# A change to a kernel

A Trainium2 kernel in raw Bass. Each change is traced through the code before it is run; then its result is given, and at the end why.

## The inputs

From the reference program:

~~~python
kernel_name = 'mk_decoder_preln_d1_seqx_r8_1f55f2'
~~~

The reference program's inputs, by name, type and shape:

~~~text
x: float32 [4, 256, 256]
ctx_512: float32 [4, 1601, 64]
L0_attn_wq: float32 [2048, 256]
L0_attn_wk: float32 [512, 256]
L0_attn_wv: float32 [512, 256]
L0_attn_wo: float32 [256, 2048]
L0_xattn_Wq: float32 [256, 256]
L0_xattn_Wkv_expand: float32 [512, 64]
L0_xattn_Wout: float32 [256, 256]
L0_ffn_w_gate: float32 [256, 1024]
L0_ffn_w_up: float32 [256, 1024]
L0_ffn_w_down: float32 [1024, 256]
~~~

## The kernel

This version passes the check below. Parts that the changes do not touch are left out, as marked.

~~~python
from contextlib import ExitStack
import numpy as np
import concourse.bass as bass
from concourse import mybir
ALU = mybir.AluOpType
ACT = mybir.ActivationFunctionType
AX = mybir.AxisListType
F32 = mybir.dt.float32
F32R = mybir.dt.float32r
BF16 = mybir.dt.bfloat16
P = 128
B, S, D = 4, 256, 256
KT = D // P
TT = S // P
H, KV, HD = 32, 8, 64
R = H // KV
HALF = HD // 2
WIN = 32
QB = 32
NQB = S // QB
WK = QB + WIN
PAIRS = KV // 2
GROUPS = KV // 4
QG = GROUPS * R
RG = QG + GROUPS
XH, XD, L = 16, 16, 64
HG = XH * XD // P
HPT = P // XD
XU0, XU1 = 4, 8
XU = XU0 + XU1
WCHUNKS = 8
# ... lines 32 to 37 stand in the diff
EARLY_SPLIT = 2
FF = 1024
FC = FF // (4 * P)
EPS = 1e-5
MASKED = -1.0e37
LAG_T, LAG_V = 3, 4
V_BLOCKS = 16 * 2 * 2 * (P // QB)
V_SECOND = V_BLOCKS - 2 * 16
ND = 4
NPT = 4
HEAD = 3
LATE_AT = (2, 4)
LAST_FILL = (13, 15)
X_FILL = {1: 0, 3: 1, 5: 2, 7: 3, 9: 4, 12: 5}
OUT0_AT = 10
IDLE_UNITS = {13: 1, 14: 1}
IDLE = {"scores": 2, "values": 1, "transposes": 1, "gates": 1, "ranks": 3, "last": 1}
HELD_AT = 2
# ... lines 56 to 63 stand in the diff
FFN_USES = [f"{w}{c}{j}" for c in range(FC) for j in range(2) for w in ("gate", "up")]
ORDER = [(u, None, k) for u, k in NEXT_USES]
ORDER += [(u, b, k) for b in range(B) for u, k in USES
          if (b + 1 < B or u not in dict(NEXT_USES)) and (b or u != "v1")]
ORDER = [("v1", 0, k) if u == "late" and b == 0 else (u, b, k) for u, b, k in ORDER]
HELD = B - 2
LAST_USES = [("up10", 1), ("wo0", 0), ("wo1", 0), ("ln20", 2), ("xq0", 1), ("late", 1), ("ln21", 0), ("xq1", 0), ("spread0", 0),
             ("spread1", 2), ("out0", 2), ("out1", 2), ("ln3", 0), ("down", 1)]
ORDER = [o for o in ORDER if o[1] != B - 1 and o[:2] != ("down", HELD)]
ORDER += [(u, HELD if u == "up10" else B - 1, k) for u, k in LAST_USES]
PLACE = {(u, b): (k, sum(o[2] == k for o in ORDER[:n])) for n, (u, b, k) in enumerate(ORDER)}
FFN_ORDER = [(u, b) for b in range(B) for u in FFN_USES if not (b == HELD and u.endswith(("10", "11")))]
n = FFN_ORDER.index((FFN_USES[0], B - 1))
FFN_BANKS = [(o, i % NF) for i, o in enumerate(FFN_ORDER[:n])]
FFN_BANKS += [(("gate10", HELD), 0), (("gate11", HELD), 1), (("up11", HELD), 2)]
FFN_BANKS += [(o, i % NF) for i, o in enumerate(FFN_ORDER[n:])]
FFN_PLACE = {o: (NM + k, sum(l == k for _, l in FFN_BANKS[:i])) for i, (o, k) in enumerate(FFN_BANKS)}
# ... lines 81 to 87 left out
def build(nc, x, ctxT, wqk, wv, wo, xwq, xwk, xwv, xwo, wgu, wd, trig, masks, ident, rowmask, out):
    es = ExitStack()
    with es:
        def sb(name, shape, dt=F32):
            return es.enter_context(nc.sbuf_tensor(name, shape, dt))
        def sem(name):
            return es.enter_context(nc.semaphore(name))
# ... lines 95 to 98 left out
        wv_sb = sb("wv_sb", [P, KT, KV * HD])
# ... lines 100 to 103 left out
        wo_sb = sb("wo_sb", [P, PAIRS, R, D])
# ... lines 105 to 111 left out
        trig_sb = sb("trig_sb", [P, 2, S])
# ... lines 113 to 117 left out
        wcols = KT * 2 * FC * 4 * P // WCHUNKS
# ... lines 119 to 122 left out
        vareps = sb("vareps", [P, 3, TT])
        power = sb("power", [P, 1])
        spare = sb("spare", [P, 1])
        rstd = sb("rstd", [P, 3, TT])
        xn = sb("xn", [P, TT, D])
        xnT = sb("xnT", [P, 2, KT, S])
        x3_hi = sb("x3_hi", [P, KT, S], F32R)
        x3_lo = sb("x3_lo", [P, KT, S], F32R)
        rope = sb("rope", [P, 2, 2, 2, S])
        qs = sb("qs", [P, PAIRS, NQB, R, QB])
# ... lines 133 to 139 stand in the diff
        warm = prob[:, 1, 0:P]
        mx = sb("mx", [P, ND, 8])
# ... lines 142 to 148 stand in the diff
                for t in ((x3_hi, x3_lo) if b + 1 < B else k2p)] for b in range(B)]
        xs_hi, xs_lo = k2p
        v2z = sb("v2z", [P, TT, XH, 2 * XD])
        o2T = sb("o2T", [P, HG, S])
        with nc.sbuf_tensor("work", [P, 16, S], F32) as work:
            pass
        q4 = sb("q4", [P, 2 * TT, HPT // 2, HG, P], F32R)
        k4 = sb("k4", [P, HPT // 2, 2, HG, S], F32R)
        raw = work[:].rearrange("p (c k) s -> p c (k s)", c=WCHUNKS)
        of_rope = [rope[:, k].rearrange("p a c s -> p (a c) s") for k in range(2)]
        hidden = [[work[:, 8:12, :], of_rope[0]] if b == HELD else [work[:, 0:4, :], work[:, 8:12, :]] for b in range(B)]
        mags = [[work[:, 12:16, :], of_rope[1] if b == HELD else work[:, 12:16, :]] for b in range(B)]
        beats = work[:, 4:7, :].bitcast(BF16).rearrange("p a (b s) -> p (a b) s", b=2)
        part_first = xn[:].rearrange("p t d -> p (t d)").bitcast(BF16).rearrange("p (k s) -> p k s", k=4)
        part_late = work[:, 0:2, :].bitcast(BF16).rearrange("p a (b s) -> p (a b) s", b=2)
        held_bf = pT[:].rearrange("p c n -> p (c n)").bitcast(BF16).rearrange("p (k s) -> p k s", s=S)
# ... lines 165 to 177 stand in the diff
        s_whalf = sem("s_whalf")
        s_wsplit = sem("s_wsplit")
        s_xhi = sem("s_xhi")
        s_xlo = sem("s_xlo")
        s_wrest = [sem(f"s_w{n}") for n in ("wo", "xattn", "d")]
        s_wo, s_xw, s_wd = s_wrest
        s_xkv = sem("s_xkv")
        s_xln = sem("s_xln")
        s_xfirst = sem("s_xfirst")
        s_ctx = sem("s_ctx")
        s_zero = sem("s_zero")
        s_cbf = sem("s_cbf")
# ... lines 190 to 197 left out
        s_sums = sem("s_sums")
# ... lines 199 to 202 left out
        s_wraw = [sem(f"s_wraw{k}") for k in range(WCHUNKS // 2)]
# ... lines 204 to 233 left out
        kx = nc.dram_tensor("kx", (2, P, HG * S), F32, kind="Internal").ap()
        qx = nc.dram_tensor("qx", (2, TT, P, HG * P), F32, kind="Internal").ap()
        def bank(name, b):
            k, _ = ring_use(name, b)
            return ps[:, BANKS_M[k] if k < NM else BANK_PT + k - NM, :]
        rank_banks = [ps[:, BANKS_M[k], :].rearrange("p (t n) -> p t n", t=2) for k in (0, 2)]
        def half_banks(name, b):
            return bank(name, b).rearrange("p (t n) -> p t n", t=2)
        def quarter_banks(name, b):
            return bank(name, b).rearrange("p (t n) -> p t n", t=4)
# ... lines 244 to 246 left out
        def wait_drained(eng, name, b):
            k, n = ring_use(name, b)
            eng.wait_ge(s_drained[k], n + 1)
# ... lines 250 to 255 left out
        def weights(g, n=1):
            if g in SPLIT:
                return wq_raw[:, :, SPLIT.index(g):SPLIT.index(g) + n]
            at = g - sum(h < g for h in SPLIT)
            return wqk_sb[:, :, at:at + n]
# ... lines 261 to 264 left out
        def drained(name, b):
            return s_drained[ring_use(name, b)[0]]
# ... lines 267 to 272 left out
        hi_c = [flat(wgu_hi[:])[:, c * wcols:(c + 1) * wcols] for c in range(WCHUNKS)]
        lo_c = [flat(wgu_lo[:])[:, c * wcols:(c + 1) * wcols] for c in range(WCHUNKS)]
        block = es.enter_context(nc.Block())
        @block.sync
        def _(sp):
            def v_blocks(b, tiles=(0, TT), done=s_vb):
                first, last = tiles
                for t in range(first, last):
                    wait_drained(sp, f"v{t}", b)
                for j in range(P // QB):
                    for own in range(2):
                        at = (j + own) // (P // QB)
# ... lines 285 to 295 stand in the diff
                    sp.dma_start(kx[part], k2p[part][:].bitcast(F32).rearrange("p g s -> p (g s)")).then_inc(s_kx, 16)
                sp.wait_ge(s_kx, 32 * n)
                for e in range(2):
                    for c in range(4):
                        sp.dma_start(k4[64 * e + c:64 * e + 64:4, :, e].rearrange("p i g s -> p i (g s)").bitcast(F32),
                                     kx[c // 2].rearrange("(i e d) n -> e d i n", e=2, d=XD)[e]).then_inc(s_k4, 16)
            def cross_queries(b, t):
                n = TT * b + t + 1
                wait_drained(sp, f"xq{t}", b)
# ... lines 305 to 307 left out
                if b == 0:
                    sp.wait_ge(s_wlo, WCHUNKS)
                elif b - 1 != HELD:
                    wait_filled(sp, "down", b - 1)
                for c in range(4):
                    sp.dma_start(q4[c::4, t].bitcast(F32).rearrange("p i g n -> p i (g n)"),
                                 qx[c % 2, t].rearrange("(i m) n -> m i n", m=2 * XD)).then_inc(s_q4[t], 16)
            def latents(b):
                for at in (0, L):
                    sp.dma_start(ctx_sb[at:at + L, :], ctxT[b]).then_inc(s_ctx, 16)
# ... lines 318 to 322 left out
            for g in (QG, QG + 1):
                sp.dma_start(weights(g)[:, :, 0], wqk[:, :, g]).then_inc(s_wk, 16)
            sp.dma_start(trig_sb[:], trig).then_inc(s_trig, 16)
            sp.dma_start(rowmask_sb[:], rowmask).then_inc(s_rows, 16)
            for g in range(0, QG, 2):
                if g == QG // 2:
# ... lines 329 to 338 left out
            for c in range(WCHUNKS // 2):
# ... lines 340 to 344 left out
            sp.wait_ge(s_zero, 2)
# ... lines 346 to 350 left out
            wait_filled(sp, "xk", None)
            latents(1)
            cross_keys(1)
            for b in range(B):
# ... lines 355 to 367 left out
                if b + 2 < B:
                    wait_filled(sp, "xk", b)
# ... lines 370 to 376 left out
        def _(pe):
# ... lines 378 to 381 left out
            def transpose_norm(name, b, n, tiles=range(TT)):
                if 0 in tiles:
                    claim(name, b)
                o = half_banks(name, b)
# ... lines 386 to 394 left out
            def rope_group(name, b, g, halves=(0, 1)):
                if 0 in halves:
                    claim(name, b)
                o = half_banks(name, b)
                for half in halves:
                    if b is not None and g in SPLIT:
                        j = SPLIT.index(g)
                        pe.wait_ge(s_xlo, b + 1)
                        if b == 0:
                            pe.wait_ge(s_wsplit, SPLIT_ORDER.index(g) + 1)
# ... lines 405 to 417 left out
            def v_tile(name, b, t, parts=range(KT)):
                if 0 in parts:
                    claim(name, b)
                for k in parts:
                    mm = pe.matmul(bank(name, b), xnT[:, 0, k, t * P:(t + 1) * P], wv_sb[:, k, :],
# ... lines 423 to 425 left out
            def unit_scores(b, i):
                u = UNITS * b + i
                if u >= 2:
                    if i < 2:
                        pe.wait_ge(s_exp, u - 1)
                    elif i < NQB + 2:
                        pe.wait_ge(s_sub, NQB * b + i - 1)
                    else:
                        pe.wait_ge(s_exp, u - 1)
                o = ps[:, BANK_S + i % 2, :]
                if i < NQB:
                    if i == 0:
                        pe.wait_ge(s_sums, RG * (b + 1))
                        pe.wait_ge(s_kd, GROUPS * (b + 1))
                    at = 0 if i == 0 else WK
                    pe.matmul(o, ident_bf[:], mask_sb[:, at:at + WK].unsqueeze(1).broadcast_to([P, KV, WK]),
                              start=True, stop=False, skip_group_check=True)
                    for p in range(PAIRS):
                        mm = pe.matmul(o[:, p * P:(p + 1) * P], qs[:, p, i].rearrange("p r s -> p (r s)"),
                                       kd[:, p, :, i * QB:i * QB + WK], start=False, stop=(p == PAIRS - 1),
                                       skip_group_check=True)
                else:
                    j = i - NQB
                    if j == 0:
                        pe.wait_ge(s_k4, 128 * (b + 1))
                        pe.wait_ge(s_q4[0], 64 * (b + 1))
                    if b == B - 1 and XU0 <= j < XU0 + 2:
                        wait_drained(pe, f"spread{j - XU0}", b)
                    elif j == XU0:
                        pe.wait_ge(s_q4[1], 64 * (b + 1))
                    tile = 0 if j < XU0 else 1
                    heads = cross_heads(j)
                    n, g, keys = len(heads), heads[0] // HPT, (tile + 1) * P
                    pairs = [h % HPT // 4 * 2 + h % 2 for h in heads[::2]]
                    pe.matmul(o.rearrange("p (g k) -> p g k", g=n)[:, :, tile * P:keys], ident_bf[:],
                              mask_sb[:, 2 * WK:].unsqueeze(1).broadcast_to([P, n, P]), start=True, stop=False,
                              skip_group_check=True)
                    for k, pair in enumerate(pairs):
                        mm = pe.matmul(o[:, 2 * k * keys:2 * (k + 1) * keys], q4[:, tile, pair, g, :],
                                       k4[:, pair, :, g, 0:keys], start=False, stop=(2 * k + 2 == n),
                                       skip_group_check=True)
                mm.then_inc(s_score, 1)
# ... lines 468 to 470 left out
            def unit_transpose(b, i):
# ... lines 472 to 479 left out
                for c in range(4):
                    mm = pe.transpose(ps[:, BANK_PT + i % 2, c * P:(c + 1) * P],
                                      prob[:, i % ND, c * P:(c + 1) * P], ident_sb[:])
                mm.then_inc(s_tr, 1)
            def unit_values(b, i):
                u = UNITS * b + i
                wait_pT(pe, u)
                pT_i = pT[:, i % NPT, :].rearrange("p (c n) -> p c n", c=4)
                if i == (0 if b else P // QB):
                    pe.wait_ge(s_vb, V_SECOND + V_BLOCKS * b)
                if i == 0:
                    if b == 0:
                        pe.wait_ge(s_vfirst, V_BLOCKS)
                    wait_drained(pe, "xk", before(b))
# ... lines 494 to 497 left out
                for p in range(PAIRS):
                    for e in range(2):
                        half, at = slice(64 * e, 64 * e + 64), 64 * (p % 2)
                        mm = pe.matmul(ps[at:at + 64, BANK_O + e, p // 2 * P:(p // 2 + 1) * P],
                                       vb[half, i % (P // QB), i // (P // QB), p, :], pT_i[half, p, :],
                                       start=True, stop=True, skip_group_check=True)
                mm.then_inc(s_av, 1)
            def cross_values(b, units):
# ... lines 506 to 509 left out
                if j == 0:
                    if b == B - 1:
                        wait_drained(pe, "up11", HELD)
                    wait_drained(pe, "xv", before(b))
# ... lines 514 to 517 left out
                for kt in range(tile + 1):
                    for i in units:
                        pT_i = pT[:, i % NPT, :].rearrange("p (c n) -> p c n", c=4)
                        for k, h in enumerate(cross_heads(i - NQB)):
                            quad = h % HPT // 2
                            o = ps[32 * quad:32 * quad + 32, BANK_O, :].rearrange("p (g s) -> p g s", g=HG)
# ... lines 524 to 527 left out
            def window_out(b, t, pair):
# ... lines 529 to 534 left out
                for r in range(R):
                    mm = pe.matmul(half_banks(use, b)[:, 0, :], window_o[t][:, pair, r, :],
                                   wo_sb[:, pair, r, :], start=(pair == 0 and r == 0),
                                   stop=(pair == PAIRS - 1 and r == R - 1))
                if pair == PAIRS - 1:
                    mm.then_inc(filled(use, b), 1)
            def latent_values(b, n=None):
                if n:
                    pe.wait_ge(s_ctx, 32 * n)
                claim("xv", b)
                for t in range(TT):
                    mm = pe.matmul(half_banks("xv", b)[:, t, :], ctx_sb[0:L, t * P:(t + 1) * P], xwv_sb,
                                   start=True, stop=True)
                mm.then_inc(filled("xv", b), 1)
            def latent_keys(b, n=None):
                if n:
                    pe.wait_ge(s_ctx, 32 * n)
                claim("xk", b)
                for g in range(HG):
                    mm = pe.matmul(half_banks("xk", b)[:, g, :], xwk_sb[:, g * P:(g + 1) * P], ctx_sb[L:2 * L, :],
                                   start=True, stop=True)
                mm.then_inc(filled("xk", b), 1)
# ... lines 557 to 571 left out
            def spread_queries(b, half):
# ... lines 573 to 576 left out
                o = half_banks(f"spread{half}", b)
# ... lines 578 to 583 left out
            def cross_out(b, t):
                pe.wait_ge(s_o2T, TT * b + t + 1)
                claim(f"out{t}", b)
                for g in range(HG):
                    mm = pe.matmul(half_banks(f"out{t}", b)[:, 0, :], o2T[:, g, t * P:(t + 1) * P],
                                   xwo_sb[:, g, :], start=(g == 0), stop=(g == HG - 1))
                mm.then_inc(filled(f"out{t}", b), 1)
            def gate_up(b, c, j, parts=("gate", "up")):
                for name in parts:
                    w = ("gate", "up").index(name)
# ... lines 594 to 599 left out
                    for n, (wp, xp, k, m) in enumerate(by_hi + by_lo):
                        if xp is x3_lo and use == "gate00":
                            wait_drained(pe, "ln3", b)
                        mm = pe.matmul(half_banks(use, b)[:, m, :], wp[:, k, w, c * 4 + 2 * j + m, :],
                                       xp[:, k, :], start=(n == 0), stop=(xp is x3_lo and k == KT - 1),
                                       skip_group_check=True)
                    mm.then_inc(filled(use, b), 1)
            def down(b, c, lanes=range(4)):
# ... lines 608 to 613 left out
                for j in lanes:
                    pe.wait_ge(s_kept, 4 * (FC * b + c) + j + 1)
                    for t in range(TT):
                        mm = pe.matmul(half_banks(*use)[:, t, :], hidden[b][c][:, j, t * P:(t + 1) * P],
# ... lines 618 to 621 left out
            def ranks():
# ... lines 623 to 625 left out
                first, second = rank_banks
                pe.matmul(first, ident_bf[:], beats[:, 2:4, :], start=True, stop=False, skip_group_check=True)
                pe.matmul(first, ident_bf[:], beats[:, 4:6, :], start=False, stop=False, skip_group_check=True)
                pe.matmul(first[:, 0, :], ident_bf[:], b01, start=False, stop=True, skip_group_check=True)
                pe.matmul(first[:, 1, :], minus_bf[:], b01, start=False, stop=True, skip_group_check=True)\
# ... lines 631 to 638 left out
            def idle(n, bank=BANKS_M[0]):
                for _ in range(n):
                    pe.matmul(ps[:, bank, 0:S], ident_sb[:], trig_sb[:, 0, :], start=True, stop=True,
                              skip_group_check=True)
            def batch(b, more):
                for i in range(HEAD, NQB + LAG_V):
                    if i < NQB:
                        unit_scores(b, i)
                    if LAG_T <= i < NQB + LAG_T:
                        unit_transpose(b, i - LAG_T)
                    if i == NQB + LAG_V - 1 and more:
                        transpose_norm("ln1", b, 3 * b + 2)
                    if i >= NQB and more:
                        window_out(b, 0, pair=i - NQB)
                    elif NQB <= i < NQB + 3:
# ... lines 654 to 659 left out
                if more:
                    wait_drained(pe, "ln1", b)
                    v_tile("v0", b, 0)
# ... lines 663 to 670 left out
                for p in range(2, PAIRS):
                    window_out(b, 1, pair=p)
                if more:
                    if b:
                        v_tile("v1", b, 1)
                    rope_group("k0", b, QG)
# ... lines 677 to 679 left out
                if more:
                    rope_group("k1", b, QG + 1, halves=(0,))
# ... lines 682 to 684 left out
                if more:
                    rope_group("k1", b, QG + 1, halves=(1,))
                for i in range(XU + LAG_V):
# ... lines 688 to 697 left out
                    elif b and i in LATE_AT:
                        down(b - 1, 1, (0, 1) if i == LATE_AT[0] else (2, 3))
                    elif i in LATE_AT:
                        v_tile("v1", b, 1, (LATE_AT.index(i),))
                    if i < XU:
                        unit_scores(b, NQB + i)
                    if LAG_T <= i < XU + LAG_T:
                        unit_transpose(b, NQB + i - LAG_T)
                    if i in LAST_FILL and more:
                        rope_group("q6", b, 6, halves=(LAST_FILL.index(i),))
# ... lines 708 to 710 left out
                    elif k >= XU0 and k % 2:
# ... lines 712 to 718 left out
                else:
                    rope_group("q7", b, 7, halves=(0,))
                cross_out(b, 1)
                if more:
                    latent_values(b, b + 2)
                    transpose_norm("ln3", b, 3 * b + 4, (0,))
                    rope_group("q7", b, 7, halves=(1,))
# ... lines 726 to 733 left out
                if b == 0:
                    pe.wait_ge(s_wlo, WCHUNKS)
# ... lines 736 to 739 left out
                if b == HELD:
                    unit_scores(b + 1, 0)
                    unit_scores(b + 1, 1)
                    gate_up(HELD, 1, 0, ("up",))
                    unit_scores(b + 1, 2)
                elif more:
                    unit_scores(b + 1, 0)
                    unit_scores(b + 1, 1)
                    down(b, 0, (0, 1))
                    unit_scores(b + 1, 2)
                    down(b, 0, (2, 3))
                else:
# ... lines 752 to 754 left out
                    idle(IDLE["last"], BANK_S)
                    down(b, 1)
            pe.wait_ge(s_warm, 1)
            for _ in range(WARM):
                pe.matmul(ps[:, BANK_O, 0:P], warm, warm, start=True, stop=True)
            pe.wait_ge(s_ident, 16)
            transpose_norm("ln1", None, 1)
            for _ in range(2):
                pe.matmul(ps[:, BANK_O, 0:P], warm, warm, start=True, stop=True)
            wait_drained(pe, "ln1", None)
            pe.wait_ge(s_wk, 16 * GROUPS)
            rope_group("k0", None, QG)
            rope_group("k1", None, QG + 1)
# ... lines 768 to 784 stand in the diff
        def _(dve):
            def row_moments(src, which, n, t, addend=None, b=None):
                m = TT * (n - 1) + t + 1
                if addend:
                    use = f"{addend}{t}"
                    wait_filled(dve, use, b)
                    dve.tensor_tensor(src[:, t, :], half_banks(use, b)[:, 0, :], src[:, t, :], ALU.add)\
                       .then_inc(drained(use, b), 1)
                    wait_drained(dve, use, b)
                dve.bn_stats(stats[:, which, t, :], src[:, t, :]).then_inc(s_stats, 1)
# ... lines 795 to 799 left out
            def normalise(src, which, n, t, prior=None):
# ... lines 801 to 803 left out
                dve.tensor_scalar(xn[:, t, :], src[:, t, :], moments[:, which, t, 0:1],
                                  rstd[:, which, t:t + 1], ALU.subtract, ALU.mult).then_inc(s_xn, 1)
            def rope_group(name, b, n):
# ... lines 807 to 809 left out
                src = half_banks(name, b)
                t = rope[:, (n - 1) % 2]
                dve.tensor_tensor(t[:, 0], src, trig_sb[:, 0:1, :].broadcast_to([P, 2, S]), ALU.mult)
                for at in (0, 64):
                    here = slice(64 - at, P - at)
                    ins = dve.tensor_tensor(t[at:at + 64, 1], src[here],
                                            trig_sb[here, 1:2, :].broadcast_to([64, 2, S]), ALU.mult)
                ins.then_inc(drained(name, b), 1)
            def rope_swapped(name, b, n):
                wait_filled(dve, name, b)
                free_ring(dve, n)
# ... lines 821 to 831 stand in the diff
                u = UNITS * b + i
                g = unit_shape(i)["g"]
                src = ps[:, BANK_S + i % 2, :].rearrange("p (g k) -> p g k", g=g)
                dve.wait_ge(s_score, u + 1)
                if i >= NQB:
                    dve.tensor_reduce(mx[:, i % ND, 0:g], src, AX.X, ALU.max, negate=True).then_inc(s_max, 1)
                    return
                dve.tensor_reduce(mx[:, i % ND, 0:g], src, AX.X, ALU.max).then_inc(s_max, 1)
                dve.wait_ge(s_max, u + 1)
                if u >= ND:
                    dve.wait_ge(s_tr, u - ND + 1)
                dve.tensor_tensor(prob[:, i % ND, :].rearrange("p (g k) -> p g k", g=g), src,
                                  mx[:, i % ND, 0:g].unsqueeze(2).broadcast_to([P, g, 512 // g]),
                                  ALU.subtract).then_inc(s_sub, 1)
            def unit_sum(b, i):
# ... lines 847 to 849 left out
                if i < NQB:
                    dve.tensor_reduce(total[:, i % ND, 0:g],
                                      prob[:, i % ND, :].rearrange("p (g k) -> p g k", g=g),
# ... lines 853 to 857 left out
            def chunk_values(b, c, j):
# ... lines 859 to 861 left out
                dve.tensor_tensor(h, h, half_banks(f"up{c}{j}", b), ALU.mult)\
                   .then_inc(drained(f"up{c}{j}", b), 1)
# ... lines 864 to 871 left out
            def keep(src, b, c, lanes=range(4)):
                for j in lanes:
                    op, least = ((ALU.is_ge, 2.0), (ALU.is_ge, 1.0), (ALU.is_ge, 0.0), (ALU.is_le, 1.0))[j]
                    h = hidden[b][c][:, j, :]
                    dve.scalar_tensor_tensor(h, src[j], least, h, op, ALU.mult).then_inc(s_kept, 1)
# ... lines 877 to 902 left out
            def unit_pT(b, i):
# ... lines 904 to 906 left out
                dve.tensor_copy(pT[:, i % NPT, :], ps[:, BANK_PT + i % 2, :]).then_inc(s_pTv, 1)
# ... lines 908 to 910 left out
            def add_out(use, at, b):
                wait_filled(dve, use, at)
                dve.tensor_tensor(rows[b], half_banks(use, at), rows[b], ALU.add)\
                   .then_inc(drained(use, at), 1)
            def queries_rest(b, t):
# ... lines 916 to 918 left out
                dve.scalar_tensor_tensor(q2p[b][1][:, t], quarter_banks(f"xq{t}", b)[:, 0:HG, :], XD ** -0.5,
                                         q2p[b][0][:, t].bitcast(F32), ALU.mult, ALU.subtract)\
                   .then_inc(drained(f"xq{t}", b), 1)
            def keys_rest(b):
                n = 1 if b is None else b + 2
                dve.wait_ge(s_k2hi, n)
                if n > 1:
                    dve.wait_ge(s_kx, 32 * (n - 1))
                dve.tensor_tensor(k2p[1][:], half_banks("xk", b), k2p[0][:].bitcast(F32), ALU.subtract)\
                   .then_inc(drained("xk", b), 1)
            def next_group(name, b, k):
                rope_group(name, b, RG * (b + 1) + k)
            def first_units(b, prior):
                unit_max(b, 0)
# ... lines 933 to 939 stand in the diff
                    if i < NQB:
                        unit_max(b, i)
                    if i <= NQB:
                        unit_sum(b, i - 1)
                if more:
                    dve.wait_ge(s_xln, 16 * (b + 2))
                    for t in range(TT):
                        row_moments(rows[b + 1], 0, 3 * b + 2, t)
                    if b:
                        add_out("down", b - 1, b - 1)
                    for t in range(TT):
                        normalise(rows[b + 1], 0, 3 * b + 2, t, ("ln3", b - 1) if b else ("ln1", None))
# ... lines 952 to 954 left out
                prior = ("ln1", b) if more else ("ln3", b - 1)
# ... lines 956 to 969 left out
                if more:
                    next_group("k0", b, 1)
# ... lines 972 to 975 left out
                if more:
                    next_group("k1", b, 2)
                for i in range(XU + LAG_V):
                    if i < XU:
                        unit_max(b, NQB + i)
                    if not more and i == 1:
                        for half in range(2):
                            wait_filled(dve, f"spread{half}", b)
                            dve.tensor_copy(q4[:, 1, 2 * half:2 * half + 2].rearrange("p i g n -> p (i g n)"),
                                            bank(f"spread{half}", b)).then_inc(drained(f"spread{half}", b), 1)
# ... lines 986 to 997 left out
                if more:
                    next_group("q6", b, 9)
# ... lines 1000 to 1002 left out
                dve.tensor_tensor(x3_lo[:], half_banks("ln3", b), x3_hi[:].bitcast(F32), ALU.subtract)\
                   .then_inc(drained("ln3", b), 1)
                if more:
                    next_group("q7", b, 10)
# ... lines 1007 to 1022 left out
            dve.memset(v2z[:], 0.0).then_inc(s_zero, 1)
# ... lines 1024 to 1029 left out
            dve.tensor_copy(ident_bf[:], ident_sb[:]).then_inc(s_cbf, 1)
# ... lines 1031 to 1033 left out
            for g in range(QG):
                (rope_swapped if g in SWAPPED else rope_group)(f"q{g}", None, GROUPS + g + 1)
                if g == QG // 2:
                    dve.wait_ge(s_masks, 16)
                    dve.tensor_copy(mask_sb[:], mask_f).then_inc(s_cbf, 1)
            first_units(0, None)
            for b in range(B):
                batch(b, b + 1 < B)
        @block.gpsimd
        def _(pool):
            def inverse_root(which, n, tiles=range(TT)):
                for t in tiles:
                    pool.wait_ge(s_var, TT * (n - 1) + t + 1)
                    pool.tensor_tensor(rstd[:, which, t:t + 1], vareps[:, which, t:t + 1], power[:],
# ... lines 1048 to 1057 stand in the diff
                    cos, sin = (t[:, k].rearrange("p c (u s) -> p c u s", s=QB) for k in (0, 1))
                else:
                    to = cos = t[:, 0]
                    sin = t[:, 1]
                pool.tensor_tensor(to, cos, sin, ALU.add).then_inc(s_sums, 1)
            def unit_norm(b, i):
                u = UNITS * b + i
                g = 8 if i < NQB else (4 if i - NQB < XU0 else 2)
                pool.wait_ge(s_inv, u + 1)
                p = prob[:, i % ND, :].rearrange("p (g k) -> p g k", g=g)
                pool.tensor_tensor(p, p, inv[:, i % ND, 0:g].unsqueeze(2).broadcast_to([P, g, 512 // g]),
                                   ALU.mult).then_inc(s_norm, 1)
# ... lines 1070 to 1073 left out
            def rest_of_weights(n):
                pool.wait_ge(s_whalf, n + 1)
                k = SPLIT.index(SPLIT_ORDER[n])
# ... lines 1077 to 1080 left out
            def batch(b, more):
# ... lines 1082 to 1087 left out
                else:
                    wait_filled(pool, "q2", HELD)
                    pool.memset(spread[:].bitcast(F32), 0.0).then_inc(s_spread, 1)
                n = 3 * b + (3 if more else 2)
                if b == 0:
                    pool.wait_ge(s_xn, TT * 2)
                    for k in range(EARLY_SPLIT):
# ... lines 1095 to 1097 left out
                if b == 0:
                    pool.wait_ge(s_xn, TT * 2 + 1)
                    for c in range(NQB - LATE + 1, WCHUNKS):
                        split_weights(c)
                    for k in range(EARLY_SPLIT, len(SPLIT) - 1):
# ... lines 1103 to 1107 left out
                if more:
                    next_group(b, "k0", 1)
                    next_group(b, "k1", 2)
# ... lines 1111 to 1117 left out
                if more:
                    next_group(b, "q6", 9)
                inverse_root(2, n + 1, (1,))
                if more:
                    next_group(b, "q7", 10)
# ... lines 1123 to 1128 left out
            pool.memset(k4[:, 2:].bitcast(F32), 0.0).then_inc(s_zero, 1)
            for g in range(GROUPS):
                rope_sums(f"k{g}", None, g + 1)
            for g in range(QG):
# ... lines 1133 to 1136 left out
        def _(act):
            def copy_norm(name, b, which):
                wait_filled(act, name, b)
                act.activation(xnT[:, which], half_banks(name, b), ACT.Copy)\
                   .then_inc(drained(name, b), 1)
            def round_rows(b):
                act.wait_ge(s_kx, 32 * (b + 1))
                wait_drained(act, "ln1", b)
                act.activation(xs_hi[:], xnT[:, 0], ACT.Copy).then_inc(s_xhi, 1)
            def half_weights(n):
                k = SPLIT.index(SPLIT_ORDER[n])
# ... lines 1148 to 1154 stand in the diff
                    ins = act.activation(kd[:, 2 * G:2 * G + 2, e, WIN:], rope[:, (n - 1) % 2, 0], ACT.Copy,
                                         scale=rowmask_sb[:, HPT + e:HPT + e + 1])
                ins.then_inc(s_kd, 1)
            def swap_halves(name, b, g):
                wait_filled(act, name, b)
                for at in (0, 64):
                    to = swaps[g][at:at + 64, :].rearrange("p (c s) -> p c s", c=2)
                    ins = act.activation(to, half_banks(name, b)[64 - at:P - at], ACT.Copy, scale=-1.0)
                ins.then_inc(s_swap, 1)
            def cross_norm(b, t):
                wait_filled(act, f"ln2{t}", b)
                act.activation(xnT[:, 1, :, t * P:(t + 1) * P], quarter_banks(f"ln2{t}", b)[:, 0:KT, :], ACT.Copy)\
                   .then_inc(drained(f"ln2{t}", b), 1)
            def cross_queries(b, t):
                wait_filled(act, f"xq{t}", b)
                if b == B - 1:
                    act.wait_ge(s_kx, 32 * B)
                act.activation(q2p[b][0][:, t], quarter_banks(f"xq{t}", b)[:, 0:HG, :], ACT.Copy,
                               scale=XD ** -0.5).then_inc(s_q2hi, 1)
            def unit_exp(b, i):
                u = UNITS * b + i
                if i < NQB:
                    act.wait_ge(s_sub, NQB * b + i + 1)
                    act.activation(prob[:, i % ND, :], prob[:, i % ND, :], ACT.Exp, scale=HD ** -0.5)\
                       .then_inc(s_exp, 1)
                    return
                act.wait_ge(s_max, u + 1)
                act.wait_ge(s_tr, u - ND + 1)
                g = 4 if i - NQB < XU0 else 2
                k = 512 // g
                for h in range(g):
                    ins = act.activation(prob[:, i % ND, h * k:(h + 1) * k],
                                         ps[:, BANK_S + i % 2, h * k:(h + 1) * k], ACT.Exp,
                                         bias=mx[:, i % ND, h:h + 1], accum_out=total[:, i % ND, h:h + 1])
                ins.then_inc(s_exp, 1)
            def unit_pT(b, i):
# ... lines 1191 to 1194 left out
                act.activation(pT[:, i % NPT, :], ps[:, BANK_PT + i % 2, :], ACT.Copy).then_inc(s_pT, 1)
            def unit_out(b, i):
                act.wait_ge(s_av, UNITS * b + i + 1)
                n = NQB // TT
                o = window_o[i // n][:, :, :, i % n * QB:(i % n + 1) * QB].rearrange("p (e c) r s -> p e c r s", e=2)
                act.activation(o, ps[:, BANK_O:BANK_O + 2, 0:2 * P].rearrange("p e (c r s) -> p e c r s", c=PAIRS // 2, r=R),
                               ACT.Copy).then_inc(s_oT, 1)
            def cross_outputs(b, t):
                act.wait_ge(s_av, UNITS * b + NQB + (XU0, XU)[t])
                tile = slice(t * P, (t + 1) * P)
                act.activation(o2T[:, :, tile], ps[:, BANK_O, :].rearrange("p (g s) -> p g s", g=HG)[:, :, tile],
                               ACT.Copy).then_inc(s_o2T, 1)
            def latent_keys(b):
                wait_filled(act, "xk", b)
                if b is not None:
                    act.wait_ge(s_kx, 32 * (b + 1))
                act.activation(k2p[0][:], half_banks("xk", b), ACT.Copy).then_inc(s_k2hi, 1)
            def latent_values(b):
                wait_filled(act, "xv", b)
                src = half_banks("xv", b).rearrange("p t (h e d) -> p t h e d", h=XH // 2, e=2)
                for e in range(2):
                    for t in range(TT):
                        ins = act.activation(v2z[:, t, e::2, e * XD:(e + 1) * XD], src[:, t, :, e, :], ACT.Copy)
                ins.then_inc(drained("xv", b), 1)
            def round_weights(c):
                act.wait_ge(s_wraw[c // 2], 16)
                act.activation(hi_c[c], raw[:, c, :], ACT.Copy).then_inc(s_whi, 1)
            def gate(b, c, j):
                use = f"gate{c}{j}"
                wait_filled(act, use, b)
                act.activation(hidden[b][c][:, 2 * j:2 * j + 2, :], half_banks(use, b), ACT.Silu)\
                   .then_inc(drained(use, b), 1)
# ... lines 1227 to 1232 left out
            def batch(b, more):
                for i in range(HEAD, NQB + LAG_V):
                    if i == NQB + LAG_V - 1 and more:
                        copy_norm("ln1", b, 0)
                    if LAG_T <= i < NQB + LAG_T:
                        unit_pT(b, i - LAG_T)
                    if i == NQB and b and not more:
                        for j in range(2):
                            magnitudes(HELD, 0, j)
                    if i >= LAG_V:
# ... lines 1243 to 1250 stand in the diff
                    v_copy("v0", b, 0)
                    round_rows(b)
                    if b == 0:
                        half_weights(EARLY_SPLIT)
                for t in range(TT):
                    if not more and t == 0:
                        for j in range(2):
                            gate(HELD, 1, j)
                        act.activation(spare[:], power[:], ACT.Exp)
                    cross_norm(b, t)
                    if not more and t == 0:
# ... lines 1262 to 1264 left out
                        for c in range(2):
                            ins = act.activation(spread[:, :, 1 + 2 * c:1 + P:4],
                                                 ident_sb[:].rearrange("p (i m) -> p i m", m=2 * XD), ACT.Copy)
                        ins.then_inc(s_spread, 1)
                    cross_queries(b, t)
                    if b == 0 and t == 0:
                        for k in range(EARLY_SPLIT + 1, len(SPLIT)):
                            half_weights(k)
                    if more:
                        if t:
                            keys(0, RG * (b + 1) + 1)
                        elif b:
                            v_copy("v1", b, 1)
                for i in range(XU + LAG_T):
                    if i >= LAG_T and (more or i >= XU0 + LAG_T):
                        unit_pT(b, NQB + i - LAG_T)
                    if i < XU:
                        unit_exp(b, NQB + i)
                    if i == 0 and more:
                        keys(1, RG * (b + 1) + 2)
                    if b == 0 and i == LATE_AT[1]:
                        v_copy("v1", b, 1)
# ... lines 1287 to 1292 left out
                act.activation(x3_hi[:], half_banks("ln3", b), ACT.Copy).then_inc(s_x3hi, 1)
# ... lines 1294 to 1299 left out
                if more:
                    unit_exp(b + 1, 0)
                    latent_keys(b)
                    for i in range(1, HEAD):
                        unit_exp(b + 1, i)
                    if b != HELD:
                        wait_filled(act, "down", b)
            copy_norm("ln1", None, 0)
            act.wait_ge(s_rows, 16)
            for G in range(GROUPS):
# ... lines 1310 to 1328 stand in the diff
    inv_freq = (1.0 / np.float32(10000.0) ** (np.arange(0, HD, 2, dtype=np.float32) / np.float32(HD)))
    angle = np.arange(S, dtype=np.float32)[:, None] * inv_freq.astype(np.float32)[None, :]
    cos, sin = np.cos(angle).T, np.sin(angle).T
    trig = np.tile(np.stack([cos, sin], axis=1), (4, 1, 1)).astype(np.float32)
    trig[P // 2:, 1] *= -1
    q, k = np.arange(QB)[:, None], np.arange(WK)[None, :]
    hidden = (k > WIN + q) | (k < q)
    first = hidden | (k < WIN)
    later = np.arange(P)[None, :] > np.arange(P)[:, None]
    masks = np.concatenate([np.tile(first, (R, 1)), np.tile(hidden, (R, 1)), later], axis=1)
    masks = np.where(masks, MASKED, 0.0).astype(np.float32)
    heads = np.arange(P)[:, None] // XD == np.arange(HPT)[None, :]
    of_pair = np.arange(P)[:, None] // QB % 2 == np.arange(2)[None, :]
    rowmask = np.concatenate([heads, of_pair], axis=1).astype(np.float32)
    return trig, masks, np.eye(P, dtype=np.float32), rowmask
def kernel(x, ctx_512, L0_attn_wq, L0_attn_wk, L0_attn_wv, L0_attn_wo, L0_xattn_Wq, L0_xattn_Wkv_expand,
# ... lines 1345 to 1348 left out
    q = a(L0_attn_wq).reshape(GROUPS, 2, 2, R, 2, HALF, D).transpose(6, 0, 3, 1, 4, 2, 5).reshape(D, QG, 2, P)
# ... lines 1350 to 1355 left out
    arrays = {
        "x": a(x),
        "ctxT": a(ctx_512)[:, :S].transpose(0, 2, 1),
        "wqk": by_k(np.concatenate([q, k], axis=1)),
        "wv": by_k(a(L0_attn_wv).T),
        "wo": a(L0_attn_wo).T.reshape(2, 2, 2, R, HD, D).transpose(1, 4, 2, 0, 3, 5).reshape(P, PAIRS, R, D),
# ... lines 1362 to 1374 left out
    args["out"] = nc.dram_tensor("out_0", (B, S, D), F32, kind="ExternalOutput").ap()
# ... lines 1376 to 1378 left out
~~~

## The check

Each version is built for the chip and then run in the instruction-level simulator with its race detector on. The run must end, and the outputs must be finite and agree with the reference within bounds. A version can fail by a data race, a semaphore race, a deadlock, NaN or inf, wrong values, a read of memory that it has not written, or a refusal by the build. The simulator fills memory that was never written with NaN and refuses most reads of bytes that still belong to an earlier tile.

## Change 1, to the kernel above

~~~diff
--- before.py
+++ after.py
@@ -32,6 +32,8 @@
 LATE = 4
 WARM = 10
 SWAPPED = (2, 3, 4, 5, 6)
+V0_AFTER = 7
+ROUNDED = 4
 UNITS = NQB + XU
 SPLIT = (3, 4, 5, 6, 7, 8, 9)
 SPLIT_ORDER = [g for g in SPLIT if g >= QG] + [g for g in SPLIT if g < QG]
@@ -56,8 +58,8 @@
 BANK_S, BANK_PT, BANK_O, BANKS_M = 0, 2, 4, (6, 7, 5)
 NM = 3
 NF = 3
-NEXT_USES = [("ln1", 0), ("k0", 1), ("k1", 2), ("q0", 0), ("q1", 1), ("q2", 2), ("q3", 0), ("v0", 1), ("q4", 2), ("q5", 0),
-             ("q6", 1), ("q7", 2), ("v1", 0), ("xv", 1), ("xk", 2)]
+NEXT_USES = [("ln1", 0), ("k0", 1), ("k1", 2), ("q0", 0), ("q1", 1), ("q2", 2), ("q3", 0), ("q4", 1), ("q5", 2), ("q6", 0),
+             ("q7", 1), ("v0", 2), ("v1", 0), ("xv", 1), ("xk", 2)]
 USES = [("wo0", 0), ("ln1", 1), ("v0", 1), ("wo1", 0), ("ln20", 2), ("xq0", 1), ("v1", 2), ("k0", 1), ("ln21", 0),
         ("k1", 2), ("xq1", 0), ("q0", 1), ("late", 0), ("q1", 2), ("q2", 1), ("q3", 0), ("q4", 2), ("out0", 1), ("q5", 0),
         ("out1", 1), ("q6", 2), ("q7", 0), ("xv", 2), ("ln3", 1), ("xk", 2), ("down", 1)]
@@ -133,7 +135,7 @@
         window_o = [qs[:, :, t * NQB // TT:(t + 1) * NQB // TT].rearrange("p c u r s -> p c (u r s)")
                     .rearrange("p c (r n) -> p c r n", r=R) for t in range(TT)]
         kd = sb("kd", [P, PAIRS, 2, WIN + S])
-        v_sb = sb("v_sb", [P, TT, KV * HD])
+        v_sb = sb("v_sb", [P, TT, 2, PAIRS, HD])
         vb = sb("vb", [P, P // QB, TT, PAIRS, HD])
         prob = sb("prob", [P, ND, 512])
         mask_f = prob[:, 0, 0:2 * WK + P]
@@ -142,7 +144,6 @@
         total = sb("total", [P, ND, 8])
         inv = sb("inv", [P, ND, 8])
         pT = sb("pT", [P, NPT, 512])
-        swaps = dict(zip(SWAPPED, (prob[:, 1], prob[:, 2], prob[:, 3], pT[:, 0], pT[:, 1])))
         ctx_sb = sb("ctx_sb", [2 * L, S])
         k2p = [sb("k2_hi", [P, HG, S], F32R), sb("k2_lo", [P, HG, S], F32R)]
         q2p = [[t[:].rearrange("p k s -> p (k s)").rearrange("p (t g n) -> p t g n", t=TT, g=HG)
@@ -165,13 +166,13 @@
         held_beats, held_part, held_wins = held_bf[:, 0:6, :], held_bf[:, 6:10, :], held_bf[:, 10:14, :]
         wins = o2T[:].rearrange("p g s -> p (g s)").bitcast(BF16).rearrange("p (k s) -> p k s", k=4)
         ps = es.enter_context(nc.psum_tensor("ps", [P, 8, 512], F32))
+        swaps = {g: ps[:, n, :] for n, g in enumerate(SWAPPED)}
         s_ident = sem("s_ident")
         s_trig = sem("s_trig")
         s_masks = sem("s_masks")
         s_rows = sem("s_rows")
         s_warm = sem("s_warm")
         s_swap = sem("s_swap")
-        s_swapped = sem("s_swapped")
         s_wk = sem("s_wk")
         s_wq = [sem(f"s_wq{k}") for k in range(QG // 2)]
         s_wv = sem("s_wv")
@@ -285,11 +286,11 @@
                         if first + at == TT:
                             continue
                         for e in range(2):
-                            src = v_sb[j * QB:(j + 1) * QB, first:min(last, TT - at), :]
-                            src = src.rearrange("p t (c e d) -> p (t c) e d", e=2, d=HD)
+                            src = v_sb[j * QB:(j + 1) * QB, first:min(last, TT - at), e]
                             to = 64 * e + WIN * (1 - own)
                             dst = vb[to:to + QB, (j + own) % (P // QB), first + at:min(last + at, TT)]
-                            sp.dma_start(dst.rearrange("p t c d -> p (t c) d"), src[:, :, e, :]).then_inc(done, 16)
+                            sp.dma_start(dst.rearrange("p t c d -> p t (c d)"), src.rearrange("p t c d -> p t (c d)"))\
+                              .then_inc(done, 16)
             def cross_keys(n):
                 wait_drained(sp, "xk", n - 2 if n > 1 else None)
                 for part in range(2):
@@ -768,17 +769,18 @@
             for g in range(QG):
                 pe.wait_ge(s_wq[g // 2], 16 if (g in SPLIT) == (g ^ 1 in SPLIT) else 32)
                 rope_group(f"q{g}", None, g)
-                if g == QG // 2 - 1:
+                if g == V0_AFTER:
                     pe.wait_ge(s_wv, 16)
                     v_tile("v0", None, 0)
             v_tile("v1", None, 1)
+            pe.wait_ge(s_cbf, 2)
+            pe.wait_ge(s_zero, 2)
+            unit_scores(0, 0)
+            unit_scores(0, 1)
             pe.wait_ge(s_xkv, 16 * 2)
             latent_values(None, 1)
+            unit_scores(0, 2)
             latent_keys(None)
-            pe.wait_ge(s_cbf, 2)
-            pe.wait_ge(s_zero, 2)
-            for i in range(HEAD):
-                unit_scores(0, i)
             for b in range(B):
                 batch(b, b + 1 < B)
         @block.vector
@@ -821,11 +823,10 @@
                 g = int(name[1:])
                 t = rope[:, (n - 1) % 2]
                 dve.wait_ge(s_swap, SWAPPED.index(g) + 1)
-                dve.tensor_tensor(t[:, 0], half_banks(name, b), trig_sb[:, 0:1, :].broadcast_to([P, 2, S]), ALU.mult)\
-                   .then_inc(drained(name, b), 1)
+                dve.tensor_tensor(t[:, 0], half_banks(name, b), trig_sb[:, 0:1, :].broadcast_to([P, 2, S]), ALU.mult)
                 other = swaps[g].rearrange("p (c s) -> p c s", c=2)
                 dve.tensor_tensor(t[:, 1], other, trig_sb[:, 1:2, :].broadcast_to([P, 2, S]), ALU.mult)\
-                   .then_inc(s_swapped, 1)
+                   .then_inc(drained(name, b), 1)
             def unit_shape(i):
                 return dict(g=8 if i < NQB else (4 if i - NQB < XU0 else 2))
             def unit_max(b, i):
@@ -933,7 +934,7 @@
                 for i in range(1, HEAD):
                     unit_max(b, i)
                     unit_sum(b, i - 1)
-                    if i == 1:
+                    if i == (1 if b else HEAD - 1):
                         keys_rest(prior)
             def batch(b, more):
                 for i in range(HEAD, NQB + LAG_V):
@@ -1048,10 +1049,7 @@
                                        ALU.pow).then_inc(s_rstd, 1)
             def rope_sums(name, b, n):
                 g = int(name[1:])
-                if b is None and name[0] == "q" and g in SWAPPED:
-                    pool.wait_ge(s_swapped, SWAPPED.index(g) + 1)
-                else:
-                    wait_drained(pool, name, b)
+                wait_drained(pool, name, b)
                 t = rope[:, (n - 1) % 2]
                 if name[0] == "q":
                     to = qs[:, 2 * (g // R):2 * (g // R) + 2, :, g % R, :]
@@ -1148,7 +1146,8 @@
                 act.activation(wq_hi[:, :, k], wq_raw[:, :, k], ACT.Copy).then_inc(s_whalf, 1)
             def v_copy(name, b, t):
                 wait_filled(act, name, b)
-                act.activation(v_sb[:, t, :], bank(name, b), ACT.Copy).then_inc(drained(name, b), 1)
+                act.activation(v_sb[:, t], bank(name, b).rearrange("p (c e d) -> p e c d", e=2, d=HD), ACT.Copy)\
+                   .then_inc(drained(name, b), 1)
             def keys(G, n):
                 act.wait_ge(s_sums, n)
                 for e in range(2):
@@ -1243,8 +1242,10 @@
                         unit_out(b, i - LAG_V)
                     if i < NQB:
                         unit_exp(b, i)
-                    if b == 0 and HEAD <= i < HEAD + EARLY_SPLIT:
-                        half_weights(i - HEAD)
+                    if b == 0 and HEAD <= i < HEAD + WCHUNKS - ROUNDED:
+                        round_weights(ROUNDED + i - HEAD)
+                    elif b == 0 and i < HEAD + WCHUNKS - ROUNDED + EARLY_SPLIT:
+                        half_weights(i - HEAD - (WCHUNKS - ROUNDED))
                     elif b and more and NQB <= i < NQB + 2:
                         magnitudes(b - 1, 1, i - NQB)
                 if more:
@@ -1310,19 +1311,21 @@
                 keys(G, G + 1)
             for g in SWAPPED:
                 swap_halves(f"q{g}", None, g)
-                if g == QG // 2 - 1:
+                if g == V0_AFTER:
                     v_copy("v0", None, 0)
-            for c in range(WCHUNKS):
+            for c in range(ROUNDED):
+                if c == ROUNDED // 2 and V0_AFTER not in SWAPPED:
+                    v_copy("v0", None, 0)
                 round_weights(c)
+            v_copy("v1", None, 1)
             act.wait_ge(s_ident, 16)
             act.activation(minus_bf[:], ident_sb[:], ACT.Copy, scale=-1.0).then_inc(s_minus, 1)
-            v_copy("v1", None, 1)
+            unit_exp(0, 0)
             act.wait_ge(s_zero, 2)
             latent_values(None)
-            unit_exp(0, 0)
+            unit_exp(0, 1)
             latent_keys(None)
-            for i in range(1, HEAD):
-                unit_exp(0, i)
+            unit_exp(0, 2)
             for b in range(B):
                 batch(b, b + 1 < B)
 def constants():
~~~

### Trace

**Step 1. The hunks.**
- Constants: adds `V0_AFTER = 7`, `ROUNDED = 4`.
- `NEXT_USES`: the startup ring order puts v0 after q7 and moves q4 to q7 to other slots.
- `v_sb` becomes `[P, TT, 2, PAIRS, HD]`.
- `swaps` leaves `prob` and `pT` for PSUM banks 0 to 4. `s_swapped` goes.
- `v_blocks`: new source slice and DMA shapes.
- PE startup: v0 after q7; scores 0 and 1 before `latent_values`, score 2 between it and `latent_keys`.
- DVE `rope_swapped`: one increment, on the second op. `keys_rest` at i=2 when b=0.
- Pool `rope_sums`: waits only on drained.
- ACT: `v_copy` reorders its input; four roundings move into batch 0, half weights to later units; startup reordered.

**Step 2. Ring slots.** Are use counts and issue order consistent? The new lists are slot 0: ln1, q0, q3, q6, v1; slot 1: k0, q1, q4, q7, xv; slot 2: k1, q2, q5, v0, xk. Each has five entries. The old lists also had five each, so `PLACE` for every batch use is unchanged. PE issues ln1, k0, k1, q0 to q7, then v0 (`if g == V0_AFTER`, with `range(QG)`, QG = 8), v1, xv, xk. That is list order per slot.

**Step 3. Swaps in PSUM: who else touches banks 0 to 4?** q2 to q6 take banks 0, 1, 2, 3, 4; the group sources lie in `BANKS_M` = 6, 7, 5, so no swap shares its source's bank. `ps` is created on the line before `swaps`.

Bank 4 also gets the warm matmuls into `ps[:, BANK_O, 0:P]`. These precede q6 on PE, and ACT waits for q6 to be filled before writing bank 4. The Trainium skill's TensorE page states that matmuls complete in program order, so that write is ordered.

Next overwrite of bank 0: `unit_scores(0, 0)`. Before its first matmul it runs `pe.wait_ge(s_sums, RG * (b + 1))`, which is 10. Pool reaches 10 only after `wait_drained(pool, name, b)` for all eight q groups, and for the swapped ones that increment now sits on the op that reads `other`. So all five swap reads are finished. Score 1 (bank 1), transposes (2, 3) and values (4) follow on the same PE queue. The new buffer's reuse is ordered by the s_sums wait.

**Step 4. Simultaneous access to one bank.** ACT and DVE both read the group's bank. DVE waits `s_swap >= SWAPPED.index(g) + 1` before its first multiply, and ACT's second half carries that increment. While DVE reads q2's swap in bank 0, ACT may write bank 1: distinct banks. The PSUM page's bank-by-quadrant rule is kept.

**Step 5. Operand legality.** ACT reads and writes fp32 in PSUM, which the PSUM page permits. Each DVE multiply has one PSUM input and `trig_sb`, so the rule of one PSUM tensor input holds.

**Step 6. Moved drained increment.** Could Pool read `t[:, 0]` too early? The first multiply carries no increment; the second, later on DVE, does. DVE is strict FIFO, so an increment on completion of the second follows the first. Early PE reuse is also excluded, since drained now comes later, after ACT's read that `s_swap` covers. Removed `s_swapped` waits: the printed wait is the one replaced. A use in left-out lines cannot be excluded.

**Step 7. v layout.** PSUM columns are c(4) e(2) d(64). The copy writes `[P, 2, PAIRS, HD]` from `"p (c e d) -> p e c d"`: equal shapes, three free dims. The old source took `(c e d)` at e; the new `v_sb[..., e]` gives `[32, T, PAIRS, HD]`, the same values. j=3, own=1: at=1, with tiles (0, 2) the source is t=0 and the destination 1:2, both T=1. With j=0: 0:2 to 0:2. The merge `(c d)` is contiguous on both sides. The DMA count stays the same, so V_BLOCKS thresholds hold.

**Step 8. Rounding split.** Startup does c = 0..3. Batch 0 starts at i=3: i=3, 4, 5, 6 round 4, 5, 6, 7; i=7, 8 give `half_weights(0)` and `(1)`; i=9 to 11 do nothing. All eight and both early halves run once, in increment order. The third arm still needs b nonzero, and both earlier arms need b == 0, so it is unaffected. Could Pool stall on a late chunk? `split_weights` for c from 5 runs after the norm loop; ACT's rounding does not wait on those splits in printed lines. Earlier chunks sit in left-out lines; the remaining count suggests c = 0..4, and chunk 4 is rounded already at i=3 after `unit_exp(0, 3)`, which needs only DVE's subtract.

**Step 9. ACT and v0.** `V0_AFTER not in SWAPPED` is true, so v0 is copied once, at c=2, after two roundings waiting on `s_wraw[0]`. Would SP be waiting on v0 before issuing that DMA? The raw loop's body and the first `v_blocks` call are left out, so this order cannot be closed; nothing printed shows SP waiting on v0 before it.

**Step 10. Startup cycle check.** PE: score 0, score 1, xv, score 2, xk. ACT: v1, exp 0, xv, exp 1, xk, exp 2. DVE: max 0, max 1, sum 0, max 2, sum 1, `keys_rest`.
- exp 0 needs subtract 0, thus score 0. Satisfied.
- PE xv claims slot 1 after q7 drained, long done by s_sums 10.
- Score 2 waits s_sub >= 1: bank 0 read by DVE. Satisfied.
- sum 1 needs s_exp 2: ACT exp 1, after xv. xv waits nothing of sum 1.
- xk claims slot 2 after v0 drained, which ACT did before exp 0.
- `keys_rest` needs s_k2hi 1, from ACT after exp 1. DVE has issued max 2 and sum 1 by then. No cycle appears.

Had `keys_rest` stayed at i=1, it would follow sum 0 and still have the same input; at i=2 it only drains xk later. `unit_values` waits that drain for bank 5, and SP's `cross_keys(1)` waits it too; neither feeds `keys_rest`.

**Step 11. Freed SBUF.** `prob` slots 1 to 3 and `pT` slots 0 and 1 no longer hold swaps. `prob` 1 held `warm`, whose PE reads precede score 2 of the count s_score that DVE waits for. Each unit writes its `prob` and `pT` slots over all 512 columns before they are read. No unwritten byte is exposed.

**Step 12. Weighing.** No fault is found in printed lines. The riskiest new access is PE's overwrite of banks 0 to 4 after the swaps, closed by `pe.wait_ge(s_sums, RG * (b + 1))` with the drained increment on the second multiply. What remains open is SP's unseen order of raw loads against v0 blocks, a possible hang. The forecast is a pass.

Verdict before the run: it passes the check (chance of passing: 85 in 100).

### Result

The version passed the check. It also gave the right result on a Trainium2 chip.

## Why change 1 passed

A near version failed with a data race:

~~~text
PsumBankConflict: PSUM bank conflict (core 0): DVE READ(ps) and the earlier Activation READ(ps) both use PSUM bank 5, partitions 0-31, and nothing orders them: the earlier instruction is Activation instruction #7 and engine DVE is only synchronized with Activation instructions through #5.
Prior Instruction I-4753 : ACT Activation out=[dt.float32@ps_set+262144:[[4096, 64], [1, 512]]] in=[dt.float32@ps_set+2560:[[4096, 64], [1, 512]], 0, -1, 0] func=ActivationFunctionType.Copy  update:S[s_swap]++1
[cut]
~~~

From that version to this one:

~~~diff
--- before.py
+++ after.py
@@ -32,5 +32,5 @@
 LATE = 4
 WARM = 10
-SWAPPED = (2, 3, 4, 5, 6, 7)
+SWAPPED = (2, 3, 4, 5, 6)
 V0_AFTER = 7
 ROUNDED = 4
@@ -167,5 +167,5 @@
         wins = o2T[:].rearrange("p g s -> p (g s)").bitcast(BF16).rearrange("p (k s) -> p k s", k=4)
         ps = es.enter_context(nc.psum_tensor("ps", [P, 8, 512], F32))
-        swaps = {g: ps[:, n % 5, :] for n, g in enumerate(SWAPPED)}
+        swaps = {g: ps[:, n, :] for n, g in enumerate(SWAPPED)}
         s_ident = sem("s_ident")
         s_trig = sem("s_trig")
@@ -823,6 +823,6 @@
                 g = int(name[1:])
                 t = rope[:, (n - 1) % 2]
+                dve.wait_ge(s_swap, SWAPPED.index(g) + 1)
                 dve.tensor_tensor(t[:, 0], half_banks(name, b), trig_sb[:, 0:1, :].broadcast_to([P, 2, S]), ALU.mult)
-                dve.wait_ge(s_swap, SWAPPED.index(g) + 1)
                 other = swaps[g].rearrange("p (c s) -> p c s", c=2)
                 dve.tensor_tensor(t[:, 1], other, trig_sb[:, 1:2, :].broadcast_to([P, 2, S]), ALU.mult)\
@@ -1157,6 +1157,4 @@
             def swap_halves(name, b, g):
                 wait_filled(act, name, b)
-                if SWAPPED.index(g) >= 5:
-                    wait_drained(act, f"q{SWAPPED[SWAPPED.index(g) - 5]}", b)
                 for at in (0, 64):
                     to = swaps[g][at:at + 64, :].rearrange("p (c s) -> p c s", c=2)
@@ -1317,4 +1315,6 @@
                     v_copy("v0", None, 0)
             for c in range(ROUNDED):
+                if c == ROUNDED // 2 and V0_AFTER not in SWAPPED:
+                    v_copy("v0", None, 0)
                 round_weights(c)
             v_copy("v1", None, 1)
~~~

The weakest place is the group's own PSUM bank: `swap_halves` reads it on ACT and `rope_swapped` reads it on DVE. It holds because `dve.wait_ge(s_swap, SWAPPED.index(g) + 1)` stands before the first multiply, and the second ACT half carries the `s_swap` increment.

The near version waits only after that multiply. Its message names a DVE read and an earlier ACT read in bank 5. Input offset 2560 is 5 × 512, so bank 5. Output offset 262144 is 64 × 4096, so partition 64, column 0, bank 0. That is the `at=64` half for q2, whose source slot 2 is bank 5 and whose swap is bank 0. DVE is ordered only through ACT #5; the pending read is #7. The part of the message shown does not name the DVE instruction. By the code it is the first multiply on q2, because past its `s_swap` wait DVE is ordered behind #7. Of the other two waits there, the one for the filled bank orders DVE after PE; the body of `free_ring(dve, n)` is left out, but the message shows that it does not cover #7 either.

The PSUM page gives the rule: two engines on one bank and quadrant collide, reads against reads included. The message enforces the same rule. The kernel before the change had this wait in the same place.

Later reuse of banks 0 to 4 is held by `pe.wait_ge(s_sums, RG * (b + 1))`, which is 10, with the drained increment on the multiply that reads the swap.

The trace in hindsight. The forecast was right. Step 4 decided it: it put both engines on the group's bank and closed the pair with the `s_swap` wait ahead of the first multiply, the very line the near version displaces. Step 3's count of 10 (8 + 2) and step 8's chunks 4 to 7 at i=3 to 6 recount correctly. Step 8's "c = 0..4" for the earlier chunk splits is a guess over left-out lines; step 9's SP order and step 10's need of sum 1 for `s_exp` 2 also rest on unseen lines. The passing run settles step 9's open doubt about a hang.

To carry over. When a helper engine copies out of a PSUM bank that another engine also reads, check that something orders the two reads, as here the wait on the helper's copy before the other engine's first access to that bank: a wait that stands only before it uses the copy does not, since two reads of one bank and quadrant also collide.
